# A change to a kernel

A Trainium2 kernel in Tile for eight cores. Each change is traced through the code before it is run; then its result is given, and at the end why.

## The inputs

From the reference program:

~~~python
kernel_name = 'mk_perceiver_d1_seqx_r2_e166c1'
~~~

The reference program's inputs, by name, type and shape, before any split over the cores:

~~~text
x: bfloat16 [4, 128, 512]
ctx_1024: bfloat16 [4, 2048, 512]
L0_xattn_Wq: bfloat16 [512, 512]
L0_xattn_bq: bfloat16 [512]
L0_xattn_Wk: bfloat16 [512, 512]
L0_xattn_bk: bfloat16 [512]
L0_xattn_Wv: bfloat16 [512, 512]
L0_xattn_bv: bfloat16 [512]
L0_xattn_Wo: bfloat16 [512, 512]
L0_xattn_bo: bfloat16 [512]
L0_attn_w_qkv: bfloat16 [1536, 512]
L0_attn_b_qkv: bfloat16 [1536]
L0_ffn_Wr: bfloat16 [512, 8]
L0_ffn_br: bfloat16 [8]
L0_ffn_W1: bfloat16 [8, 512, 1024]
L0_ffn_b1: bfloat16 [8, 1024]
L0_ffn_W2: bfloat16 [8, 1024, 512]
L0_ffn_b2: bfloat16 [8, 512]
~~~

## The kernel

This version passes the check below. Lines that stand in the diff are not repeated here, as marked.

~~~python
import contextlib
import concourse.bass as bass
from concourse import mybir
from concourse.masks import make_identity
from concourse.replica_groups import get_hbm_peer
BF = mybir.dt.bfloat16
FH = mybir.dt.float16
F32 = mybir.dt.float32
I32 = mybir.dt.int32
ALU = mybir.AluOpType
ACTF = mybir.ActivationFunctionType
AX = mybir.AxisListType
ET = mybir.EngineType
EPS = 1e-5
ISQ = 1.0 / (32.0 ** 0.5)
ALL8 = ("core_a", "core_b", "hbm")
G8 = [list(range(8))]
ZHI, ZLO = 1e30, 1e-30
def input_shard_spec():
    return {
        "x": (("core_a", "core_b"), None, None),
        "ctx_1024": (("core_a", "core_b"), "hbm", None),
        "L0_ffn_W1": (ALL8, None, None),
        "L0_ffn_W2": (ALL8, None, None),
        "L0_ffn_b1": (ALL8, None),
        "L0_ffn_b2": (ALL8, None),
    }
def kernel(tc, ins, outs):
    nc = tc.nc
    out = outs[0]
    x, ctx = ins["x"], ins["ctx_1024"]
    with contextlib.ExitStack() as es:
        sb = es.enter_context(tc.sbuf_pool(name="sb", bufs=1))
        wk = es.enter_context(tc.sbuf_pool(name="wk", bufs=3))
        ps = es.enter_context(tc.psum_pool(name="ps", bufs=1))
        def T(shape, dt, name):
            return sb.tile(shape, dt, name=name)
        def W(shape, dt):
            return ps.tile(shape, dt, name="w", tag="w", bufs=3)
        def B(tag, shape, dt):
            return ps.tile(shape, dt, name=tag, tag=tag)
        pid_s = nc.sync.partition_id()
        pid_v = nc.vector.partition_id()
        pid_a = nc.scalar.partition_id()
        wz = T([128, 512], BF, "wz")
        nc.vector.memset(wz[:], 0.0)
        onesq = T([128, 128], BF, "onesq")
        nc.vector.memset(onesq[:], 1.0)
        idf = T([128, 128], F32, "idf")
        make_identity(nc, idf[:])
        mhalf = T([128, 1], F32, "mhalf")
        nc.gpsimd.memset(mhalf[:], -0.5)
        brow = T([128, 4, 512], BF, "brow")
        nc.gpsimd.memset(brow[:], 0.0)
        idb = T([128, 128], BF, "idb")
        nc.vector.tensor_copy(idb[:], idf[:])
        idh = T([128, 128], FH, "idh")
        nc.vector.tensor_copy(idh[:], idf[:])
        iot = T([64, 8], F32, "iot")
        nc.gpsimd.iota(iot[:], pattern=[[1, 8]], base=0, channel_multiplier=0, allow_small_or_imprecise_dtypes=True)
        pj = T([128, 4], F32, "pj")
        nc.vector.tensor_copy(pj[0:64, 0:1], iot[:, bass.ds(pid_v, 1)])
        nc.vector.tensor_copy(pj[0:64, 1:2], iot[:, bass.ds(pid_v % 2, 1)])
        nc.vector.tensor_copy(pj[0:64, 2:3], iot[:, bass.ds((pid_v + 1) % 2, 1)])
        pja = T([64, 2], F32, "pja")
        nc.scalar.copy(pja[:, 0:1], iot[:, bass.ds(pid_a % 2, 1)])
        nc.scalar.copy(pja[:, 1:2], iot[:, bass.ds((pid_a + 1) % 2, 1)])
        def warm(n, w=512):
            pw = W([128, 512], F32)
            for _ in range(n):
                nc.tensor.matmul(pw[:, 0:w], wz[:, 0:128], wz[:, 0:w], start=True, stop=True)
        x_sb = T([128, 512], BF, "x_sb")
        cx = T([128, 8, 512], BF, "cx")
        wq = T([128, 4, 512], BF, "wq")
        wkk = T([128, 4, 512], BF, "wkk")
        wv = T([128, 4, 512], BF, "wv")
        wo = T([128, 4, 512], BF, "wo")
        wqn = T([128, 12, 512], BF, "wqn")
        xo = T([128, 512], BF, "xo")
        w1 = T([128, 4, 1024], BF, "w1")
# ... lines 81 to 86 stand in the diff
            eng.dma_start(out=cx[:, a:b, :], in_=ctx[0, 128 * a:128 * b, :].rearrange("(t p) d -> p t d", p=128))
        nrow = {}
# ... lines 89 to 103 stand in the diff
        nc.sync.dma_start(out=wo[:], in_=kpn(ins["L0_xattn_Wo"]))
        jj = pid_s % 2
        nc.sync.dma_start(out=xo[0:64, :], in_=x[0, bass.ds(jj * 64, 64), :])
        nc.sync.dma_start(out=xo[64:128, :], in_=x[0].rearrange("(h j q) d -> j h q d", h=16, j=2)[bass.ds(jj, 1)])
        nc.sync.dma_start(out=brow[0:1, 1, :], in_=ins["L0_xattn_bo"][:].unsqueeze(0))
        nc.sync.dma_start(out=brow[0:1, 2, :], in_=ins["L0_attn_b_qkv"][1024:1536].unsqueeze(0))
        nc.sync.dma_start(out=brow[0:1, 3, :], in_=ins["L0_ffn_b2"][:])
        ldrow(nc.sync, "bqk", ins["L0_attn_b_qkv"][0:1024].unsqueeze(0), 1024)
        ldrow(nc.sync, "b1", ins["L0_ffn_b1"][:], 2048)
        ldrow(nc.sync, "br", ins["L0_ffn_br"][:].unsqueeze(0), 3072)
        nc.sync.dma_start(out=w1[:], in_=kpn(ins["L0_ffn_W1"][0]))
        nc.sync.dma_start(out=w2[:], in_=kpn(ins["L0_ffn_W2"][0]))
        nc.sync.dma_start(out=wr[:], in_=kpn(ins["L0_ffn_Wr"]))
        def row(nm, a, n):
            o = nrow[nm]
            return rows[:, o + a:o + a + n]
        def cols(nm, n, name):
            t = T([128, n], F32, name)
            pb = W([128, n], F32)
            for c in range(n):
                nc.tensor.matmul(pb[:, c:c + 1], row(nm, 128 * c, 128), onesq[0:1, 0:1], start=True, stop=True)
            nc.vector.tensor_copy(t[:], pb[:])
            return t
        def ln(src, n, dst, o=0):
            st = wk.tile([128, 6], F32, name="st")[o:o + n]
            mv = wk.tile([128, 2], F32, name="mv")[o:o + n]
            rs = wk.tile([128, 1], F32, name="rs")[o:o + n]
            nc.vector.bn_stats(st, src)
            nc.vector.bn_aggr(mv, st)
            ve = wk.tile([128, 1], F32, name="ve")[o:o + n]
            nc.vector.tensor_scalar(ve, mv[:, 1:2], EPS, None, op0=ALU.add)
# ... lines 135 to 141 stand in the diff
        qT = T([128, 4, 128], FH, "qT")
        cT = T([128, 4, 1024], BF, "cT")
        kT = T([128, 4, 1024], BF, "kT")
        Z = T([128, 8, 4, 4], F32, "Z")
        pv = B("pv", [128, 4, 128], F32)
        wT = T([128, 4, 1536], BF, "wT")
        def trans(i):
            p = W([128, 4, 128], BF)
            for k in range(4):
                nc.tensor.transpose(p[:, k, :], cx[:, i, k * 128:(k + 1) * 128], idb[:])
            nc.vector.tensor_copy(cT[:, :, i * 128:(i + 1) * 128], p[:])
        def wtrans(o):
# ... lines 154 to 160 stand in the diff
        def kproj(g, c):
            p = W([128, 512], F32)
# ... lines 163 to 170 stand in the diff
            return scs
# ... lines 172 to 231 stand in the diff
        dt4 = T([64, 4], F32, "dt4")
        m16 = T([128, 16], F32, "m16")
        sel = T([128, 4, 4, 16], BF, "sel")
        nc.gpsimd.memset(sel[:], 0.0)
        zz = T([128, 2], F32, "zz")
        nc.vector.tensor_reduce(zz[:, 0:1], Z[:].rearrange("p a b c -> p (a b c)"), axis=AX.X, op=ALU.max)
        nc.vector.tensor_reduce(zz[:, 1:2], Z[:].rearrange("p a b c -> p (a b c)"), axis=AX.X, op=ALU.min)
        zb = T([128, 1], F32, "zb")
        nc.vector.tensor_scalar(zb[:], zz[:, 0:1], ZHI, None, op0=ALU.is_gt)
        bad = T([128, 1], BF, "bad")
        nc.vector.scalar_tensor_tensor(bad[:], zz[:, 1:2], ZLO, zb[:], op0=ALU.is_lt, op1=ALU.add)
        pf = W([1, 1], F32)
        nc.tensor.matmul(pf[:], bad[:], onesq[:, 0:1], start=True, stop=True)
        fl = T([1, 1], I32, "fl")
        nc.vector.tensor_scalar(fl[:], pf[:], 0.5, None, op0=ALU.is_gt)
        flv = nc.values_load(fl[0:1, 0:1], engines=(ET.PE, ET.DVE, ET.Activation, ET.Pool, ET.SP), min_val=0, max_val=1)
        with tc.If(flv != 0):
            nc.tensor.matmul(pv[:].rearrange("p a b -> p (a b)"), wz[:, 0:128], wz[:], start=True, stop=False, skip_group_check=True)
            with tc.For_i(0, 8) as i:
                kS = wk.tile([128, 4, 128], BF, name="kS", bufs=1)
# ... lines 252 to 258 stand in the diff
                    d = wk.tile([128, 4, 128], F32, name="sdif", bufs=1)
                    nc.vector.tensor_reduce(m[:], scs[r][:], axis=AX.X, op=ALU.max)
                    nc.vector.tensor_tensor(d[:], scs[r][:], m[:].unsqueeze(2).broadcast_to([128, 4, 128]), op=ALU.subtract)
                    nc.scalar.activation(E[:, r], d[:], ACTF.Exp, scale=ISQ)
                p = vproj(cS)
                zx = wk.tile([128, 4, 4], F32, name="zx")
                pvm(E, zv(E, p, zx[:]), False, False)
        aS = T([128, 2, 4, 128], BF, "aS")
        aO = T([128, 2, 4, 128], BF, "aO")
        aR = T([128, 2, 4, 128], BF, "aR")
        def evac(dst, ja, jv):
            for z in range(2):
                pvr = pv[:].rearrange("p c (h j q) -> p c h j q", j=2, q=4)
                d1 = dst[:, z, :, 0:64]
                d2 = dst[:, z, :, 64:128].rearrange("p c (h q) -> p c h q", q=4)
                if z == 0:
                    nc.scalar.copy(d1, pv[:, :, bass.ds(ja * 64, 64)])
                    nc.scalar.copy(d2, pvr[:, :, :, bass.ds(ja, 1), :].rearrange("p c h j q -> p c h (j q)"))
                else:
                    nc.vector.tensor_tensor(d1, pv[:, :, bass.ds(jv * 64, 64)], dst[:, 0, :, 0:64], op=ALU.subtract)
                    nc.vector.tensor_tensor(d2, pvr[:, :, :, bass.ds(jv, 1), :].rearrange("p c h j q -> p c h (j q)"), dst[:, 0, :, 64:128].rearrange("p c (h q) -> p c h q", q=4), op=ALU.subtract)
        evac(aS, (pid_a + 1) % 2, (pid_v + 1) % 2)
        with tc.collective(replica_groups=G8, shared_outs=[aR[:]], sems=1, alternate_barrier_sems=True) as cc:
            (sem,) = cc.sems
            for arm in tc.SwitchCoreId([ET.Pool], n=128):
                peer = get_hbm_peer(arm.pa)
# ... lines 285 to 327 stand in the diff
                    nc.tensor.matmul(sc[64 * half:64 * half + 64, c // 2, :], qk2[c // 2][32 * r:32 * r + 32, 0, c % 2, :], qk2[c // 2][32 * r:32 * r + 32, 1, c % 2, :], start=True, stop=True, tile_position=(32 * r, 64 * half), skip_group_check=True)
                m2 = wk.tile([128, 2], F32, name="m2", bufs=4)
                P = wk.tile([128, 2, 64], BF, name="P", bufs=4)
                nc.vector.tensor_reduce(m2[:], sc[:], axis=AX.X, op=ALU.max)
                nm2 = wk.tile([128, 2], F32, name="nm2", bufs=4)
                nc.vector.tensor_scalar(nm2[:], m2[:], -ISQ, None, op0=ALU.mult)
# ... lines 334 to 376 stand in the diff
        tTf = T([128, 4, 64], F32, "tTf")
        nc.vector.tensor_copy(tTf[:], p[:])
        p = W([64, 8], F32)
        nc.tensor.matmul(p[:], onesq[0:1, 0:64], row("br", 0, 8), start=True, stop=False, skip_group_check=True)
        for k in range(4):
            nc.tensor.matmul(p[:], tTf[:, k, :], wrf[:, k, :], start=False, stop=(k == 3), skip_group_check=True)
        lg = T([64, 8], F32, "lg")
        nc.vector.tensor_copy(lg[:], p[:])
        mx = T([64, 8], F32, "mx")
        ix = T([64, 8], mybir.dt.uint32, "ix")
        nc.vector.max(mx[:], lg[:])
        nc.vector.max_index(ix[:], mx[:], lg[:])
        ixf = T([64, 1], F32, "ixf")
        nc.vector.tensor_copy(ixf[:], ix[:, 0:1])
        ex = T([64, 8], F32, "ex")
        nc.vector.tensor_scalar(ex[:], lg[:], mx[:, 0:1], None, op0=ALU.subtract)
        nc.scalar.activation(ex[:], ex[:], ACTF.Exp)
        se = T([64, 1], F32, "se")
        nc.vector.tensor_reduce(se[:], ex[:], axis=AX.X, op=ALU.add)
        nc.vector.reciprocal(se[:], se[:])
        Gt = T([64, 8], F32, "Gt")
        nc.vector.tensor_scalar(Gt[:], iot[:], ixf[:], se[:], op0=ALU.is_equal, op1=ALU.mult)
        GA = T([64, 8, 8], F32, "GA")
        with tc.collective(replica_groups=G8, shared_outs=[GA[:]], sems=1) as cc:
            (sem,) = cc.sems
            inc = cc.remote_dma_broadcast_einops(GA[:], Gt[:], remote_sem=sem, repeat="R p f -> S p R f")
            cc.wait_inc(sem, inc, acquire=[GA[:]])
        nc.vector.tensor_reduce(du[:], idf[0:64, 0:64].rearrange("p (t u) -> p u t", u=16), axis=AX.X, op=ALU.add)
        nc.vector.tensor_reduce(dt4[:], idf[0:64, 0:64].rearrange("p (t u) -> p t u", u=16), axis=AX.X, op=ALU.add)
        nc.vector.tensor_reduce(m16[:], idf[:].rearrange("p (r u) -> p u r", u=16), axis=AX.X, op=ALU.add)
        for t in range(4):
            nc.gpsimd.tensor_copy(sel[:, t, t, :], m16[:])
        hm = T([128, 8, 512], BF, "hm")
        ftags = ["pv", "sc1", "sc2", "sc3"]
        for m in range(8):
            p = B(ftags[m % 4], [128, 512], F32)
            for k in range(4):
                rhs = tA[:].rearrange("p R (k t u) -> p k t R u", k=4, t=4)[:, k]
                nc.tensor.matmul(p[:], w1[:, k, m * 128:(m + 1) * 128], rhs, start=(k == 0), stop=(k == 3))
            if m % 2 == 0:
                nc.scalar.activation(hm[:, m, :], p[:], ACTF.Relu, bias=b1f[:, m:m + 1])
            else:
                nc.vector.tensor_scalar(hm[:, m, :], p[:], b1f[:, m:m + 1], 0.0, op0=ALU.add, op1=ALU.max)
        L = T([64, 8, 16], F32, "L")
        nc.vector.tensor_tensor(L[:], GA[:, :, bass.ds(pid_v, 1)].broadcast_to([64, 8, 16]), du[:].unsqueeze(1).broadcast_to([64, 8, 16]), op=ALU.mult)
        p = W([128, 4], F32)
# ... lines 423 to 454 stand in the diff
~~~

## The check

Each version is built for the chip and then run in the instruction-level simulator with its race detector on. The run must end, and the outputs must be finite and agree with the reference within bounds. A version can fail by a data race, a semaphore race, a deadlock, NaN or inf, wrong values, a read of memory that it has not written, or a refusal by the build. The simulator fills memory that was never written with NaN and refuses most reads of bytes that still belong to an earlier tile. Tile gives a tile its slot at its first write; tiles of one tag take their slots in the order in which the code first writes them, while other ready work may be reordered; a deadlock over slots is found when the kernel is built.

## Change 1, to the kernel above

~~~diff
--- before.py
+++ after.py
@@ -81,6 +81,7 @@
         w2 = T([128, 8, 512], BF, "w2")
         wr = T([128, 4, 8], BF, "wr")
         rows = T([1, 3080], BF, "rows")
+        bvb = T([128, 512], BF, "bvb")
         def kpn(w):
             return w.rearrange("(k p) n -> p k n", p=128)
         def ctl(eng, a, b):
@@ -89,15 +90,15 @@
         def ldrow(eng, nm, src, o):
             eng.dma_start(out=rows[:, o:o + src.shape[-1]], in_=src)
             nrow[nm] = o
-        nc.sync.dma_start(out=x_sb[:], in_=x[0])
-        ctl(nc.scalar, 0, 2)
+        ctl(nc.sync, 0, 2)
+        ctl(nc.scalar, 2, 4)
         nc.sync.dma_start(out=wkk[:], in_=kpn(ins["L0_xattn_Wk"]))
-        ctl(nc.scalar, 2, 4)
+        nc.scalar.dma_start(out=x_sb[:], in_=x[0])
         ldrow(nc.sync, "bk", ins["L0_xattn_bk"][:].unsqueeze(0), 0)
+        nc.sync.dma_start(out=wq[:], in_=kpn(ins["L0_xattn_Wq"]))
         ldrow(nc.sync, "bq", ins["L0_xattn_bq"][:].unsqueeze(0), 512)
-        nc.sync.dma_start(out=wq[:], in_=kpn(ins["L0_xattn_Wq"]))
         nc.sync.dma_start(out=wv[:], in_=kpn(ins["L0_xattn_Wv"]))
-        nc.sync.dma_start(out=brow[0:1, 0, :], in_=ins["L0_xattn_bv"][:].unsqueeze(0))
+        nc.sync.dma_start(out=bvb[:], in_=ins["L0_xattn_bv"][:].unsqueeze(0).broadcast_to([128, 512]))
         ctl(nc.sync, 4, 6)
         ctl(nc.sync, 6, 8)
         nc.sync.dma_start(out=wqn[:], in_=ins["L0_attn_w_qkv"].rearrange("(o p) d -> p o d", p=128))
@@ -135,7 +136,6 @@
             nc.gpsimd.tensor_tensor(rs, ve, mhalf[o:o + n, :], op=ALU.pow)
             nc.vector.tensor_scalar(dst, src, mv[:, 0:1], rs, op0=ALU.subtract, op1=ALU.mult)
             return mv[:, 0:1], rs
-        warm(12)
         xn = T([128, 512], FH, "xn")
         ln(x_sb[:], 128, xn[:])
         xnT = T([128, 4, 128], FH, "xnT")
@@ -154,7 +154,7 @@
             p = W([128, 4, 128], BF)
             for k in range(4):
                 nc.tensor.transpose(p[:, k, :], wqn[:, o, k * 128:(k + 1) * 128], idb[:])
-            if o % 3 < 2:
+            if o % 4 < 3:
                 nc.scalar.copy(wT[:, :, o * 128:(o + 1) * 128], p[:])
             else:
                 nc.vector.tensor_copy(wT[:, :, o * 128:(o + 1) * 128], p[:])
@@ -163,8 +163,8 @@
             for k in range(4):
                 nc.tensor.matmul(p[:], wkk[:, k, c * 128:(c + 1) * 128], cT[:, k, g * 512:(g + 1) * 512], start=(k == 0), stop=(k == 3))
             nc.scalar.activation(kT[:, c, g * 512:(g + 1) * 512], p[:], ACTF.Identity, bias=bkc[:, c:c + 1])
-        def scores(kt):
-            scs = [B(f"sc{r}", [128, 4, 128], F32) for r in range(4)]
+        def scores(kt, exact=False):
+            scs = [B(f"sc{r}", [128, 4, 128], F32) if r or not exact else W([128, 4, 128], F32) for r in range(4)]
             for c in range(4):
                 for r in range(4):
                     nc.tensor.matmul(scs[r][:, c, :], kt[32 * r:32 * r + 32, c, :], qT[32 * r:32 * r + 32, c, :], start=True, stop=True)
@@ -172,60 +172,71 @@
         def vproj(ct):
             p = W([128, 512], F32)
             for k in range(4):
-                nc.tensor.matmul(p[:], ct[:, k, :], wv[:, k, :], start=(k == 0), stop=False)
-            nc.tensor.matmul(p[:], onesq[:], brow[:, 0, :], start=False, stop=True)
+                nc.tensor.matmul(p[:], ct[:, k, :], wv[:, k, :], start=(k == 0), stop=(k == 3))
             return p
-        def zv(E, p, z):
+        def zv(E, p, z, last=False):
+            vb = wk.tile([128, 512], BF, name="vb")
+            nc.vector.tensor_tensor(vb[:], p[:], bvb[:], op=ALU.add)
             t1 = wk.tile([128, 4, 4, 64], BF, name="t1")
-            nc.vector.tensor_tensor(t1[:, 0:2], E[:, 0:2, :, 0:64], E[:, 0:2, :, 64:128], op=ALU.add)
-            nc.gpsimd.tensor_tensor(t1[:, 2:4], E[:, 2:4, :, 0:64], E[:, 2:4, :, 64:128], op=ALU.add)
+            nc.vector.tensor_tensor(t1[:], E[:, :, :, 0:64], E[:, :, :, 64:128], op=ALU.add)
             t2 = wk.tile([128, 4, 4, 32], BF, name="t2")
             nc.vector.tensor_tensor(t2[:], t1[:, :, :, 0:32], t1[:, :, :, 32:64], op=ALU.add)
             nc.vector.tensor_reduce(z, t2[:], axis=AX.X, op=ALU.add)
             rz = wk.tile([128, 4, 4], F32, name="rz")
             nc.vector.reciprocal(rz[:], z)
             vs = wk.tile([128, 4, 4, 32], BF, name="vs")
-            nc.vector.tensor_tensor(vs[:], p[:].rearrange("p (c r d) -> p c r d", c=4, r=4), rz[:].rearrange("p r c -> p c r").unsqueeze(3).broadcast_to([128, 4, 4, 32]), op=ALU.mult)
+            eng = nc.vector if last else nc.gpsimd
+            eng.tensor_tensor(vs[:], vb[:].rearrange("p (c r d) -> p c r d", c=4, r=4), rz[:].rearrange("p r c -> p c r").unsqueeze(3).broadcast_to([128, 4, 4, 32]), op=ALU.mult)
             return vs
         def pvm(E, vs, first, last):
             for c in range(4):
                 for r in range(4):
                     nc.tensor.matmul(pv[32 * r:32 * r + 32, c, :], vs[:, c, r, :], E[:, r, c, :], start=(first and c == 0), stop=last, tile_position=(0, 32 * r), skip_group_check=True)
-        for i in range(4):
-            trans(i)
-        bkc = cols("bk", 4, "bkc")
-        bqc = cols("bq", 4, "bqc")
-        for c in range(4):
-            kproj(0, c)
-        pt = W([128, 4, 128], FH)
-        for k in range(4):
-            nc.tensor.transpose(pt[:, k, :], xn[:, k * 128:(k + 1) * 128], idh[:])
-        nc.vector.tensor_copy(xnT[:], pt[:])
-        pq = W([128, 4, 128], F32)
-        for c in range(4):
-            for k in range(4):
-                nc.tensor.matmul(pq[:, c, :], wq[:, k, c * 128:(c + 1) * 128], xnT[:, k, :], start=(k == 0), stop=(k == 3))
-        nc.vector.tensor_tensor(qT[:], pq[:], bqc[:].unsqueeze(2).broadcast_to([128, 4, 128]), op=ALU.add)
-        extra = {0: [lambda: trans(4), lambda: trans(5)], 1: [lambda: trans(6), lambda: trans(7)],
-                 2: [lambda: kproj(1, 0), lambda: kproj(1, 1)], 3: [lambda: kproj(1, 2), lambda: kproj(1, 3)]}
-        for i in range(4, 8):
-            extra[i] = [lambda o=o: wtrans(o) for o in range(3 * (i - 4), 3 * (i - 4) + 3)]
-        prev = None
-        for i in range(8):
-            E = wk.tile([128, 4, 4, 128], BF, name="E")
-            scs = scores(kT[:, :, i * 128:(i + 1) * 128])
-            for r in range(4):
-                nc.scalar.activation(E[:, r], scs[r][:], ACTF.Exp, scale=ISQ)
-            p = vproj(cT[:, :, i * 128:(i + 1) * 128])
-            vs = zv(E, p, Z[:, i])
-            if prev is not None:
-                pvm(*prev, first=(i == 1), last=False)
-            for f in extra[i]:
-                f()
-            prev = (E, vs)
-        pvm(*prev, first=False, last=True)
-        bqkc = cols("bqk", 8, "bqkc")
-        b1f = cols("b1", 8, "b1f")
+        X1 = None
+        PEQ = {ET.PE}
+        with tc.manual_schedule(engines=PEQ):
+            warm(9)
+            for i in range(4):
+                trans(i)
+            bkc = cols("bk", 4, "bkc")
+            for c in range(4):
+                kproj(0, c)
+            pt = W([128, 4, 128], FH)
+            for k in range(4):
+                nc.tensor.transpose(pt[:, k, :], xn[:, k * 128:(k + 1) * 128], idh[:])
+            nc.vector.tensor_copy(xnT[:], pt[:])
+            bqc = cols("bq", 4, "bqc")
+            pq = W([128, 4, 128], F32)
+            for c in range(4):
+                for k in range(4):
+                    nc.tensor.matmul(pq[:, c, :], wq[:, k, c * 128:(c + 1) * 128], xnT[:, k, :], start=(k == 0), stop=(k == 3))
+            nc.vector.tensor_tensor(qT[:], pq[:], bqc[:].unsqueeze(2).broadcast_to([128, 4, 128]), op=ALU.add)
+            extra = {0: [lambda: trans(4), lambda: trans(5)], 1: [lambda: trans(6), lambda: trans(7)],
+                     2: [lambda: kproj(1, 0), lambda: kproj(1, 1)], 3: [lambda: kproj(1, 2), lambda: kproj(1, 3)]}
+            pend = []
+            for i in range(8):
+                E = wk.tile([128, 4, 4, 128], BF, name="E", bufs=4)
+                scs = scores(kT[:, :, i * 128:(i + 1) * 128])
+                for r in range(4):
+                    nc.scalar.activation(E[:, r], scs[r][:], ACTF.Exp, scale=ISQ)
+                p = vproj(cT[:, :, i * 128:(i + 1) * 128])
+                for f in extra.get(i, []):
+                    f()
+                vs = zv(E, p, Z[:, i], last=(i == 7))
+                pend.append((E, vs))
+                if i >= 2:
+                    pvm(*pend[i - 2], first=(i == 2), last=False)
+            for o in range(4):
+                wtrans(o)
+            pvm(*pend[6], first=False, last=False)
+            bqkc = cols("bqk", 8, "bqkc")
+            b1f = cols("b1", 8, "b1f")
+            for o in range(4, 8):
+                wtrans(o)
+            pvm(*pend[7], first=False, last=True)
+            X1 = B("sc0", [128, 512], F32)
+            nc.tensor.matmul(X1[:], idb[:], xo[:], start=True, stop=False, skip_group_check=True)
+            nc.tensor.matmul(X1[:], onesq[:], brow[:, 1, :], start=False, stop=False, skip_group_check=True)
         wrf = T([128, 4, 8], F32, "wrf")
         nc.gpsimd.tensor_copy(wrf[:], wr[:])
         du = T([64, 16], F32, "du")
@@ -252,7 +263,7 @@
                 cS = wk.tile([128, 4, 128], BF, name="cS", bufs=1)
                 nc.vector.tensor_copy(kS[:], kT[:, :, bass.ds(i * 128, 128)])
                 nc.vector.tensor_copy(cS[:], cT[:, :, bass.ds(i * 128, 128)])
-                scs = scores(kS)
+                scs = scores(kS, exact=True)
                 E = wk.tile([128, 4, 4, 128], BF, name="E")
                 for r in range(4):
                     m = wk.tile([128, 4], F32, name="smax")
@@ -285,43 +296,35 @@
                 cc.remote_dma(aR[:], aS[:], remote_sem=sem, pid=peer.peer_pid, routing_id=peer.peer_routing_id, dma_engine_mask=peer.peer_dma_mask)
             cc.wait_inc(sem, 16, acquire=[aR[:]])
         evac(aO, pid_a % 2, pid_v % 2)
-        X1 = B("sc0", [128, 512], F32)
-        nc.tensor.matmul(X1[:], idb[:], xo[:], start=True, stop=False, skip_group_check=True)
-        nc.tensor.matmul(X1[:], onesq[:], brow[:, 1, :], start=False, stop=False, skip_group_check=True)
-        for z in range(2):
-            for c in range(4):
-                nc.tensor.matmul(X1[:], aO[:, z, c, :], wo[:, c, :], start=False, stop=False, skip_group_check=True)
-        for z in range(2):
-            for c in range(4):
-                nc.tensor.matmul(X1[:], aR[:, z, c, :], wo[:, c, :], start=False, stop=(z == 1 and c == 3), skip_group_check=True)
-        h1 = T([64, 512], BF, "h1")
-        ln(X1[0:64, :], 64, h1[:])
-        warm(10)
-        hT = T([128, 4, 64], BF, "hT")
-        p = W([128, 4, 64], BF)
-        for k in range(4):
-            nc.tensor.transpose(p[:, k, :], h1[:, k * 128:(k + 1) * 128], idb[0:64, 0:64])
-        nc.vector.tensor_copy(hT[:], p[:])
-        qk2 = [T([128, 2, 2, 64], BF, f"qk2{hf}") for hf in range(2)]
-        for hf in range(2):
-            p = W([128, 2, 2, 64], F32)
-            for qk in range(2):
-                for c2 in range(2):
-                    o = 4 * qk + 2 * hf + c2
-                    for k in range(4):
-                        nc.tensor.matmul(p[:, qk, c2, :], wT[:, k, o * 128:(o + 1) * 128], hT[:, k, :], start=(k == 0), stop=(k == 3))
-            nc.vector.tensor_tensor(qk2[hf][:], p[:], bqkc[:].rearrange("p (q f c) -> p f q c", q=2, f=2)[:, hf].unsqueeze(3).broadcast_to([128, 2, 2, 64]), op=ALU.add)
-        va = T([64, 512], BF, "va")
-        p = W([64, 512], F32)
-        for k in range(4):
-            nc.tensor.matmul(p[:], hT[:, k, :], wT[:, k, 1024:1536], start=(k == 0), stop=False)
-        nc.tensor.matmul(p[:], onesq[:, 0:64], brow[:, 2, :], start=False, stop=True)
-        nc.scalar.copy(va[:], p[:])
-        PTs = []
-        for hf in range(2):
-            pp = W([64, 4, 128], BF)
-            for r2 in range(2):
-                r = 2 * hf + r2
+        with tc.manual_schedule(engines={ET.PE, ET.DVE, ET.Activation}):
+            warm(2)
+            for z in range(2):
+                for c in range(4):
+                    nc.tensor.matmul(X1[:], aO[:, z, c, :], wo[:, c, :], start=False, stop=False, skip_group_check=True)
+            for z in range(2):
+                for c in range(4):
+                    nc.tensor.matmul(X1[:], aR[:, z, c, :], wo[:, c, :], start=False, stop=(z == 1 and c == 3), skip_group_check=True)
+            h1 = T([64, 512], BF, "h1")
+            for o in range(8, 12):
+                wtrans(o)
+            ln(X1[0:64, :], 64, h1[:])
+            warm(6)
+            hT = T([128, 4, 64], BF, "hT")
+            p = W([128, 4, 64], BF)
+            for k in range(4):
+                nc.tensor.transpose(p[:, k, :], h1[:, k * 128:(k + 1) * 128], idb[0:64, 0:64])
+            nc.vector.tensor_copy(hT[:], p[:])
+            qk2 = [T([128, 2, 2, 64], BF, f"qk2{hf}") for hf in range(2)]
+            for hf in range(2):
+                p = W([128, 2, 2, 64], F32)
+                for qk in range(2):
+                    for c2 in range(2):
+                        o = 4 * qk + 2 * hf + c2
+                        for k in range(4):
+                            nc.tensor.matmul(p[:, qk, c2, :], wT[:, k, o * 128:(o + 1) * 128], hT[:, k, :], start=(k == 0), stop=(k == 3))
+                nc.vector.tensor_tensor(qk2[hf][:], p[:], bqkc[:].rearrange("p (q f c) -> p f q c", q=2, f=2)[:, hf].unsqueeze(3).broadcast_to([128, 2, 2, 64]), op=ALU.add)
+            Ps = []
+            for r in range(4):
                 sc = B("pv" if r == 0 else f"sc{r}", [128, 2, 64], F32)
                 for c in range(4):
                     half = c % 2
@@ -334,43 +337,61 @@
                 rs2 = wk.tile([128, 2], F32, name="rs2", bufs=4)
                 for c2 in range(2):
                     nc.scalar.activation(P[:, c2, :], sc[:, c2, :], ACTF.Exp, scale=ISQ, bias=nm2[:, c2:c2 + 1], accum_out=rs2[:, c2:c2 + 1])
-                rr2 = wk.tile([128, 2], F32, name="rr2", bufs=4)
-                nc.vector.reciprocal(rr2[:], rs2[:])
-                Pn = wk.tile([128, 2, 64], BF, name="Pn", bufs=4)
-                nc.vector.tensor_tensor(Pn[:], P[:], rr2[:].unsqueeze(2).broadcast_to([128, 2, 64]), op=ALU.mult)
-                for c2 in range(2):
-                    nc.tensor.transpose(pp[:, r2 * 2 + c2, :], Pn[:, c2, :], idb[:])
-            PT = T([64, 4, 128], BF, f"PT{hf}")
-            if hf == 0:
-                nc.scalar.copy(PT[:], pp[:])
-            else:
-                nc.vector.tensor_copy(PT[:], pp[:])
-            PTs.append(PT)
-        oC = T([32, 16, 4, 4, 4], BF, "oC")
-        for hf in range(2):
-            p = W([32, 16, 4, 2, 4], F32)
-            for r2 in range(2):
-                for c in range(4):
-                    r = 2 * hf + r2
-                    h = 4 * c + r
-                    nc.tensor.matmul(p[:, :, c, r2, :].rearrange("d u q -> d q u"), va[:, 32 * h:32 * h + 32], PTs[hf][:, r2 * 2 + c // 2, 64 * (c % 2):64 * (c % 2) + 64], start=True, stop=True, skip_group_check=True)
-            (nc.scalar.copy if hf == 0 else nc.vector.tensor_copy)(oC[:, :, :, 2 * hf:2 * hf + 2, :].rearrange("d u c r q -> d u c (r q)"), p[:].rearrange("d u c r q -> d u c (r q)"))
-        for u in range(16):
-            nc.tensor.matmul(X1[64:128, 32 * u:32 * u + 32], oC[:, u].rearrange("d c r q -> d (c r q)"), idb[0:32, 0:32], start=False, stop=True, tile_position=(0, 64), skip_group_check=True)
-        t16 = T([128, 512], BF, "t16")
-        mu2, rs_2 = ln(X1[64:128, :], 64, t16[64:128, :], 64)
-        tT = T([128, 256], BF, "tT")
-        p = W([128, 4, 64], BF)
-        for k in range(4):
-            nc.tensor.transpose(p[:, k, :], t16[64:128, k * 128:(k + 1) * 128], idb[64:128, 64:128])
-        nc.vector.tensor_copy(tT[:], p[:].rearrange("p k t -> p (k t)"))
+                Ps.append((P, rs2))
+            va = T([64, 512], BF, "va")
+            pw = W([64, 512], F32)
+            for k in range(4):
+                nc.tensor.matmul(pw[:], hT[:, k, :], wT[:, k, 1024:1536], start=(k == 0), stop=False)
+            nc.tensor.matmul(pw[:], onesq[:, 0:64], brow[:, 2, :], start=False, stop=True)
+            warm(2)
+            PTs = []
+            for hf in range(2):
+                pp = W([64, 4, 128], BF)
+                for r2 in range(2):
+                    P, rs2 = Ps[2 * hf + r2]
+                    rr2 = wk.tile([128, 2], F32, name="rr2", bufs=4)
+                    nc.vector.reciprocal(rr2[:], rs2[:])
+                    Pn = wk.tile([128, 2, 64], BF, name="Pn", bufs=4)
+                    nc.vector.tensor_tensor(Pn[:], P[:], rr2[:].unsqueeze(2).broadcast_to([128, 2, 64]), op=ALU.mult)
+                    for c2 in range(2):
+                        nc.tensor.transpose(pp[:, r2 * 2 + c2, :], Pn[:, c2, :], idb[:])
+                    if hf == 0 and r2 == 0:
+                        warm(1)
+                PT = T([64, 4, 128], BF, f"PT{hf}")
+                if hf == 0:
+                    nc.scalar.copy(va[:], pw[:])
+                    nc.scalar.copy(PT[:], pp[:])
+                else:
+                    nc.vector.tensor_copy(PT[:], pp[:])
+                PTs.append(PT)
+            oC = T([32, 16, 4, 4, 4], BF, "oC")
+            for hf in range(2):
+                p = W([32, 16, 4, 2, 4], F32)
+                for r2 in range(2):
+                    for c in range(4):
+                        r = 2 * hf + r2
+                        h = 4 * c + r
+                        nc.tensor.matmul(p[:, :, c, r2, :].rearrange("d u q -> d q u"), va[:, 32 * h:32 * h + 32], PTs[hf][:, r2 * 2 + c // 2, 64 * (c % 2):64 * (c % 2) + 64], start=True, stop=True, skip_group_check=True)
+                (nc.scalar.copy if hf == 0 else nc.vector.tensor_copy)(oC[:, :, :, 2 * hf:2 * hf + 2, :].rearrange("d u c r q -> d u c (r q)"), p[:].rearrange("d u c r q -> d u c (r q)"))
+            warm(2)
+            for u in range(16):
+                nc.tensor.matmul(X1[64:128, 32 * u:32 * u + 32], oC[:, u].rearrange("d c r q -> d (c r q)"), idb[0:32, 0:32], start=False, stop=True, tile_position=(0, 64), skip_group_check=True)
+            warm(9)
+            t16 = T([128, 512], BF, "t16")
+            mu2, rs_2 = ln(X1[64:128, :], 64, t16[64:128, :], 64)
+            tT = T([128, 256], BF, "tT")
+            p = W([128, 4, 64], BF)
+            for k in range(4):
+                nc.tensor.transpose(p[:, k, :], t16[64:128, k * 128:(k + 1) * 128], idb[64:128, 64:128])
+            nc.vector.tensor_copy(tT[:], p[:].rearrange("p k t -> p (k t)"))
+            warm(4)
+            t32 = T([128, 512], F32, "t32")
+            nc.vector.tensor_scalar(t32[64:128, :], X1[64:128, :], mu2, rs_2, op0=ALU.subtract, op1=ALU.mult)
         tA = T([128, 8, 256], BF, "tA")
         with tc.collective(replica_groups=G8, shared_outs=[tA[:]], sems=1) as cc:
             (sem,) = cc.sems
             inc = cc.remote_dma_broadcast_einops(tA[:], tT[:], remote_sem=sem, repeat="R p f -> S p R f")
             cc.wait_inc(sem, inc, acquire=[tA[:]])
-        t32 = T([128, 512], F32, "t32")
-        nc.vector.tensor_scalar(t32[64:128, :], X1[64:128, :], mu2, rs_2, op0=ALU.subtract, op1=ALU.mult)
         p = W([128, 4, 64], F32)
         for k in range(4):
             nc.tensor.transpose(p[:, k, :], t32[64:128, k * 128:(k + 1) * 128], idf[64:128, 64:128])
@@ -423,32 +444,33 @@
         nc.tensor.matmul(p[:], L[:].rearrange("p a b -> p (a b)"), dt4[:], start=True, stop=True)
         g = T([128, 4], F32, "g")
         nc.vector.tensor_copy(g[:], p[:])
-        ys = T([128, 4, 512], BF, "ys")
         rb = T([128, 4, 512], BF, "rb")
         of = T([128, 512], BF, "of")
         oa = T([64, 8, 512], BF, "oa")
-        with tc.collective(replica_groups=G8, shared_outs=[rb[:], oa[:]], sems=4) as cc:
-            pieces = [(0, 2), (2, 3), (3, 4)]
+        pieces = [[(0, 0, 512), (1, 0, 512)], [(2, 0, 512)], [(3, 0, 256), (3, 256, 512)]]
+        tags = iter(["pv", "sc1", "sc2", "sc3", "pv"])
+        n = 0
+        with tc.collective(replica_groups=G8, shared_outs=[rb[:], oa[:]], sems=6) as cc:
             incs = []
-            for (a, b), sem in zip(pieces, cc.sems[:3]):
-                for tt in range(a, b):
-                    p = B(ftags[tt], [128, 512], F32)
-                    nc.tensor.matmul(p[:], onesq[:], brow[:, 3, :], start=True, stop=False)
+            for pc, parts in enumerate(pieces):
+                for tt, a, b in parts:
+                    ys = T([128, 1, b - a], BF, f"ys{n}")
+                    p = B(next(tags), [128, b - a], F32)
+                    nc.tensor.matmul(p[:], onesq[:], brow[:, 3, a:b], start=True, stop=False)
                     for m in range(8):
-                        nc.tensor.matmul(p[:], hm[:, m, tt * 128:(tt + 1) * 128], w2[:, m, :], start=False, stop=(m == 7))
-                    nc.vector.tensor_scalar(ys[:, tt, 0:256], p[:, 0:256], g[:, tt:tt + 1], None, op0=ALU.mult)
-                    nc.scalar.activation(ys[:, tt, 256:512], p[:, 256:512], ACTF.Copy, scale=g[:, tt:tt + 1])
-                incs.append(cc.remote_dma_broadcast_einops(rb[:, a:b, :], ys[:, a:b, :], remote_sem=sem, rearrange="R (S u) t n -> S (R u) t n", sizes={"u": 16}))
-            for (a, b), sem, inc in zip(pieces, cc.sems[:3], incs):
-                cc.wait_inc(sem, inc, acquire=[rb[:, a:b, :]])
-                for tt in range(a, b):
-                    nc.tensor.matmul(X1[64:128, :], sel[:, tt].rearrange("p a b -> p (a b)"), rb[:, tt, :], start=False, stop=True, tile_position=(0, 64), skip_group_check=True)
-            nc.vector.tensor_copy(of[64:128, 0:256], X1[64:128, 0:256])
-            nc.scalar.copy(of[64:128, 256:512], X1[64:128, 256:512])
-            sem = cc.sems[3]
+                        nc.tensor.matmul(p[:], hm[:, m, tt * 128:(tt + 1) * 128], w2[:, m, a:b], start=False, stop=(m == 7))
+                    if n % 2 == 0:
+                        nc.vector.tensor_scalar(ys[:, 0, :], p[:], g[:, tt:tt + 1], None, op0=ALU.mult)
+                    else:
+                        nc.scalar.activation(ys[:, 0, :], p[:], ACTF.Copy, scale=g[:, tt:tt + 1])
+                    incs.append((tt, a, b, cc.sems[n], cc.remote_dma_broadcast_einops(rb[:, tt:tt + 1, a:b], ys[:], remote_sem=cc.sems[n], rearrange="R (S u) t n -> S (R u) t n", sizes={"u": 16})))
+                    n += 1
+            for tt, a, b, sem, inc in incs:
+                cc.wait_inc(sem, inc, acquire=[rb[:, tt:tt + 1, a:b]])
+                nc.tensor.matmul(X1[64:128, a:b], sel[:, tt].rearrange("p a b -> p (a b)"), rb[:, tt, a:b], start=False, stop=True, tile_position=(0, 64), skip_group_check=True)
+            nc.vector.tensor_copy(of[64:128, :], X1[64:128, :])
+            sem = cc.sems[5]
             inc = cc.remote_dma_broadcast_einops(oa[:], of[64:128, :], remote_sem=sem, repeat="R p f -> S p R f")
             cc.wait_inc(sem, inc, acquire=[oa[:]])
         for b in range(4):
-            for j in range(2):
-                eng = (nc.sync, nc.scalar)[j]
-                eng.dma_start(out=out[b].rearrange("(h j q) d -> j h q d", j=2, q=4)[j], in_=oa[:, 2 * b + j, :])
+            (nc.sync, nc.scalar)[b % 2].dma_start(out=out[b].rearrange("(h j q) d -> h q j d", j=2, q=4), in_=oa[:, 2 * b:2 * b + 2, :])
~~~

### Trace

**1. Hunks in order.**
- New `bvb` [128,512] BF. The x/ctx loads are re-queued, and bv goes to `bvb` instead of `brow[0:1,0]`.
- `warm(12)` is removed; `wtrans` splits its copies by `o % 4`.
- `scores(exact)` takes tag `w` for r=0.
- `vproj` loses its bias matmul. `zv` adds `vb`, and its final multiply moves to GpSimd except for the last trip.
- The main loop sits under `manual_schedule({PE})`. `pvm` lags by two, `E` has bufs=4, and X1 opens early on `sc0`.
- The second phase sits under a PE/DVE/Activation manual schedule, with `Ps`, `pw`, `wtrans(8..11)` and an early `t32`.
- The tail has five pieces, tiles `ys0..4` and six semaphores. Output stores go one per batch.

**2. Bias and new operands.** `bvb` is written whole by a DMA whose source repeats over 128 partitions; a source may repeat. `vb = p + bvb` has one PSUM input on VectorE, so it is legal. The GpSimd multiply reads `vb` and `rz`, both SBUF, and writes `vs` in SBUF, so no PSUM operand reaches GpSimd. `brow[:,0]` stays zero and has no printed reader left. `vproj` now stops at k=3, and the bias is added once, in `vb`.

**3. PSUM banks.** `w` takes 3, and `pv, sc0..sc3` take 5: 8 of 8. X1 now holds `sc0` from the end of the first block. Does the fallback `If` ask for `sc0` while X1 lives? `W([128, 4, 128], F32) if` r is 0 and exact, so its four score tiles are w, sc1, sc2, sc3. Then `vproj` takes another `w`. Two of three slots are used, and scs[0] frees after the `d` subtraction. The 2 KiB tile fills one bank, and each row tile r still has its own bank.

**4. X1's bits.** The first matmul is `start=True` over 128×512 and sets all bits of that bank. Every later X1 matmul has `start=False`. The fallback's `start=True` goes to `pv`, another bank. As the Trainium skill states for PSUM, first_mm clears only the output's own bank and quadrants, so the residual survives the `If`.

**5. Main loop, PE order fixed.**
- Trip 0: scores(0), vproj (w), trans(4) (w), trans(5) (w).
- Trip 1: scores(1), then vproj needs a `w` slot back, such as that of trip 0's `p`. The reader of trip 0's `p` is `vb(0)`, which needs only `p` and `bvb`, so it can run.
- Trip 2: scores, vproj, kproj(1,0), kproj(1,1), then pvm(0) with first=True.
- Trip 3 finishes kproj(1,2..3) before scores(4) reads columns 512 on.
- Trip 7: pvm(5). Afterwards come pvm(6) and pvm(7).

Could `vs` with three slots deadlock? vs(i) reuses the slot of i−3. pvm(i−3) is issued at the end of trip i−1, before pvm(i−2) in trip i. For i=7 it waits on pvm(4), from trip 6. No cycle.

E(i) with four slots needs pvm(i−4), from trip i−2. With three it would need pvm(i−3), also earlier. `vb` has three slots, and vb(i) needs vs(i−3), which precedes it.

**6. Mixed bufs on `E`.** The loop says `bufs=4`; the fallback uses `name="E"` with the pool default of 3. Whether the builder objects to differing counts under one tag is not shown. Either count suffices: step 5 works with 3, and every E reader ends at pvm(7), before the `If`.

**7. wT coverage.** o=0..7 are written in the first block, and qk2 reads o = 4qk+2hf+c2, 0..7. o=8..11 are written before `pw` reads columns 1024:1536. Activation copies 8, 9 and 10; VectorE copies 11. `bqkc` and `b1f` are made before their uses.

**8. Second block, three engines in order.** VectorE's order is the wtrans(11) copy, ln, hT, qk2 adds, m2/nm2 for r=0..3, then reciprocals and Pn. None needs a later PE result. GpSimd's pow lies between two VectorE ops of ln, and it depends only on the earlier one.

Tag `w` is tight around `pw`: the order is pw, warm(2), pp0, warm(1). Can warm(1) stall for ever? If it takes warm(2)'s slot, that is free after PE writes. If it takes pw's slot, it waits for `nc.scalar.copy(va[:], pw[:])`. On Activation that follows the `wtrans` copies and the exps, which need transposes and scores already issued by PE, and it precedes the PT copy of pp0. So PE resumes and writes the remaining transposes.

`P`, `rs2` and the others have bufs=4 for four live trips. `pv` for r=0 waits for the evac reads, issued before the block.

**9. Early t32.** `mu2` and `rs_2` come from the third ln; `mv` has three slots and there are three ln calls. t32 reads X1 after the sixteen oC matmuls and before the sel matmuls write, and Tile tracks both orders. Only partitions 64:128 are written and later transposed.

**10. Tail.** Pieces by n: (0,0,512), (1,0,512), (2,0,512), (3,0,256), (3,256,512). Five tags come from an iterator of five. n=4 reuses `pv` after n=0's VectorE read. Each piece has its own semaphore, 0..4, and the gather takes 5: six in all. `ys[:]` [128,1,b−a] matches `rb[:, tt:tt+1, a:b]` in t and n. The waits acquire exactly the slice each sel matmul reads, and `of[64:128]` is fully copied.

**11. Output store.** The destination view is [16,4,2,512] and the source [64,2,512]: 65536 elements each. The source partition is 4h+q, followed by j and d, the same order as h q j d. The destination needs four dims, since h steps 4096, q 512 and j 2048. The removed form already paired [16,4,512] with [64,512], so unequal ranks over equal order are accepted. The Trainium skill takes a DMA's SBUF partition from dim 0, and here the source's dim 0 is the only partition dim. It mentions a 4-D shape for DMA, but does not say whether the builder balances these two patterns.

**12. Space.** Growth is `bvb` 1 KiB, `vb` 3 KiB and one more E at 4 KiB. A rough sum stays near 190 KiB, below 208.

**13. Weighing.** No cycle, lost wait or stale read was found. The riskiest new sharing is X1 held on `sc0` across the fallback, closed by the `W` choice in `scores(..., exact=True)`. The residual doubt is a builder refusal, over the four-dim store or the two bufs counts on `E`. The forecast is a pass.

Verdict before the run: it passes the check (chance of passing: 71 in 100).

### Result

The version was refused by the build.

~~~text
AssertionError: In a pool, same tags must have the same bufs, align_bytes and offset, but bufs 3 != 4 or align_bytes 32 != 32 or offset None != None for
~~~

## Trying a fix

Step 6 left this open. The 4 is the main loop's `name="E", bufs=4`; the 3 is the default of pool `wk`, taken by the fallback's `name="E")`. The builder demands one count per tag. The fallback must state 4 too, which keeps the change's lag of two.

~~~diff
--- before.py
+++ after.py
@@ -265,5 +265,5 @@
                 nc.vector.tensor_copy(cS[:], cT[:, :, bass.ds(i * 128, 128)])
                 scs = scores(kS, exact=True)
-                E = wk.tile([128, 4, 4, 128], BF, name="E")
+                E = wk.tile([128, 4, 4, 128], BF, name="E", bufs=4)
                 for r in range(4):
                     m = wk.tile([128, 4], F32, name="smax")
~~~

Both printed `E` tiles then ask for four slots, and the other printed `wk` tags agree with themselves. No space is added, since the tag already needed four slots of 4 KiB. The refusal came early in the build, so it may have hidden others: the four-dim output store, the sliced broadcasts of the tail, or slot order under the manual schedules. No cycle is seen there, so a pass is more likely than not. Chance of passing: 72 in 100.

The patched version was refused by the build.

~~~text
ValueError: Unable to balance aps with more than 3 dims for APs out and oa_1515 with shapes [16, 4, 2, 512] and [64, 2, 1, 512]; aps [[4096, 16], [512, 4], [2048, 2], [1, 512]] and [[4096, 64], [512, 2], [1, 1], [1, 512]]
Generated at kernel.py:476
ant_traceback:   File "test.py", line 546, in test_kernel
_ret = kernel(tc, ins, outs)
File "kernel.py", line 476, in kernel
(nc.sync, nc.scalar)[b % 2].dma_start(out=out[b].rearrange("(h j q) d -> h q j d", j=2, q=4), in_=oa[:, 2 * b:2 * b + 2, :])
I-1597: ACT DMACopy wait:S[DMAHW0_88]>=48 wait:S[DMAHOSTGEN0_88]>=64 wait:S[collective_0_88]>=32 out=[sym_ap(out)] in=[sym_ap(oa_1515)] queue=qActDynamicHW mode=Copy oob_is_err=True cce_op=AluOpType.bypass single_packet=False ant_dge_precooked=False  update:S[DMAHW0_88]+=16 layer=timed_kernel
~~~

### A second try, on top of the first

The first cause held: the refusal over `E` is gone, and the output store it hid now shows. Step 11 left this point open. For `out` the message lists h with step 4096 and count 16, q with 512 and 4, j with 2048 and 2, and the row of 512. Four q steps make 2048, not 4096, so h and q cannot merge, and j lies between them in memory; four dims stay, and the builder balances three. `oa_1515` has 64 partitions, then j. The change set this off by storing both j in one DMA. Fixing j leaves [16, 4, 512] against [64, 512], the pairing that passed before. Splitting over j needs two DMAs a batch, while splitting over h would need sixteen. No other printed DMA has this view.

~~~diff
--- before.py
+++ after.py
@@ -474,3 +474,4 @@
             cc.wait_inc(sem, inc, acquire=[oa[:]])
         for b in range(4):
-            (nc.sync, nc.scalar)[b % 2].dma_start(out=out[b].rearrange("(h j q) d -> h q j d", j=2, q=4), in_=oa[:, 2 * b:2 * b + 2, :])
+            for j in range(2):
+                (nc.sync, nc.scalar)[j].dma_start(out=out[b].rearrange("(h j q) d -> j h q d", j=2, q=4)[j], in_=oa[:, 2 * b + j, :])
~~~

The eight stores have the views that the kernel before the change built and passed with, and together they cover every row of `out` once. Tracing reached the kernel's last statement, so earlier statements were accepted as written. What may still fail comes later: scheduling under the two manual blocks, where slots of tag `w` are tight, and the run with its race detector and bounds. No cycle or stale read is seen in the printed code. Chance of passing: 80 in 100.

The patched version passed the check.

The run confirms both edits together: the patched version builds and passes the check, though it was not run on a chip. The patch cures both refusals and adds no ordering. The first run had already shown that equal counts for `E` end the first one. The second try named scheduling under the manual blocks as still to come, but the refused DMA already carries waits such as `wait:S[collective_0_88]>=32`, and such waits are placed only after order and slots are assigned. What is given up is one part of the change, the single output store per batch: there are again two, one per j, on alternate queues.

## Why change 1 failed

Within one pool, tiles of one tag share one set of slots, so every call must have the same `bufs`, given or by the pool default; the message asks the same of `align_bytes` and `offset`. Before the change both calls for E took the pool's default, and that agreement protected the fallback line.

The second refusal has its own rule: the builder balances the two access patterns of a DMA only up to three dims. The removed store fixed j by an index and so stayed within three.

On a chip. The build refuses this version, so no program exists and nothing reaches a chip.

The trace in hindsight. Step 6 stood on the first cause and left it: "Whether the builder objects to differing counts under one tag is not shown. Either count suffices". It tested whether three or four slots avoid a stall, which is true, but the build compares the two declarations and never asks which would do. Step 13 kept the point only as residual doubt and forecast a pass.

Step 11 stood on the second fault. It counted four dims in the destination, then leaned on the removed form, where "unequal ranks over equal order are accepted". That form had three dims at most, so it showed nothing about four. Equal order and equal element counts were not enough. Step 13 named this store too, so both refusals were the doubts that it had weighed too lightly.

Step 12 gives "near 190 KiB" without any terms. Its growth figures (1, 3 and 4 KiB) recount, and the printed tiles of `sb` and `wk` add up to about 186 KiB, so the estimate holds.

Step 4 speaks of the fallback's `start=True` as if it went to `pv` alone. The matmuls of `scores` and the first one of `vproj` also start there, but in the banks of w, sc1, sc2 and sc3, so its conclusion for X1 stands.

The patched version passed with the rest of the change in place, which bears out the forecast for those parts.

To carry over. When a change gives `bufs=` to one tile call, look for every other call in that pool with the same tag or name, including those in a fallback branch, and check that each gives the same count, explicitly or through the pool default, and the same `align_bytes` and `offset`. When it merges DMAs, count the dims that cannot merge: a form accepted with three proves nothing about four.
